# A change to a kernel

A Trainium2 kernel in Tile for eight cores. Each change is traced through the code before it is run; then its result is given, and at the end why.

## The inputs

From the reference program:

~~~python
kernel_name = 'mk_recurrent_d1_jaxref_r8_78caa7'
~~~

The reference program's inputs, by name, type and shape, before any split over the cores:

~~~text
L0_attn_hidden_states: bfloat16 [2, 1024, 512]
L0_attn_in_proj_w: bfloat16 [10304, 512]
L0_attn_conv_weight: bfloat16 [6144, 4]
L0_attn_conv_bias: bfloat16 [6144]
L0_attn_dt_bias: bfloat16 [64]
L0_attn_A_log: bfloat16 [64]
L0_attn_D: bfloat16 [64]
L0_attn_norm_weight: bfloat16 [4096]
L0_attn_out_proj_w: bfloat16 [512, 4096]
L0_ffn_lora_A: bfloat16 [8, 16, 512]
L0_ffn_lora_B: bfloat16 [8, 512, 16]
L0_ffn_W: bfloat16 [512, 512]
L0_ffn_bias: bfloat16 [512]
L0_ffn_lora_weights: bfloat16 [8]
~~~

## The kernel

This version passes the check below.

~~~python
from contextlib import ExitStack
import concourse.bass as bass
from concourse import mybir
from concourse.kernels.custom_comms.mesh import (
    tile_mesh_allgather_device,
    tile_mesh_reducescatter_device,
)
dt = mybir.dt
ALU = mybir.AluOpType
AF = mybir.ActivationFunctionType
BF = dt.bfloat16
F32 = dt.float32
ALL = ("core_a", "core_b", "hbm")
RG = [list(range(8))]
B, L, DM = 2, 1024, 512
NBLK, CPB, Q = 4, 4, 128
LOG_FLOOR = -87.0
NEG = -30000.0
def input_shard_spec():
    return {
        "L0_attn_dt_bias": (ALL,),
        "L0_attn_A_log": (ALL,),
        "L0_attn_D": (ALL,),
        "L0_attn_norm_weight": (ALL,),
        "L0_attn_out_proj_w": (None, ALL),
        "L0_ffn_lora_B": (None, ALL, None),
        "L0_ffn_W": (ALL, None),
        "L0_ffn_bias": (ALL,),
    }
def kernel(tc, ins, outs):
    nc = tc.nc
    V, S, G, T = nc.vector, nc.scalar, nc.gpsimd, nc.tensor
    X = ins["L0_attn_hidden_states"]
    W = ins["L0_attn_in_proj_w"]
    CW, CB_ = ins["L0_attn_conv_weight"], ins["L0_attn_conv_bias"]
    out = outs[0]
    pid = nc.partition_id()
    ET = mybir.EngineType
    with ExitStack() as es:
        cp = es.enter_context(tc.sbuf_pool(name="const", bufs=1))
        wp = es.enter_context(tc.sbuf_pool(name="work", bufs=2))
        kp = es.enter_context(tc.sbuf_pool(name="chunk", bufs=3))
        pmm = es.enter_context(tc.psum_pool(name="pmm", bufs=4))
        psm = es.enter_context(tc.psum_pool(name="psm", bufs=1))
        py = es.enter_context(tc.psum_pool(name="py", bufs=1))
        pos = es.enter_context(tc.psum_pool(name="pos", bufs=1))
        pto = es.enter_context(tc.psum_pool(name="pto", bufs=1))
        xs = [cp.tile([128, CPB, DM], BF, name=f"xs{n}") for n in range(NBLK)]
        xT = [cp.tile([128, CPB * 4, Q], BF, name=f"xT{n}") for n in range(NBLK)]
        wT = {nm: cp.tile([128, 4, r], BF, name=f"wT{nm}") for nm, r in (("c", 128), ("b", 128), ("x", 512), ("z", 512))}
        hb = cp.tile([128, 6, 2, 3 + L], BF, name="hb")
        Gt = cp.tile([128, 16, 128], BF, name="Gt")
        R = cp.tile([128, 8, CPB, 128], BF, name="R")
        ones = cp.tile([128, 128], BF, name="ones")
        mh = cp.tile([128, 4], F32, name="mh")
        ident = cp.tile([128, 128], BF, name="ident")
        triu = cp.tile([128, 128], BF, name="triu")
        tril = cp.tile([128, 128], BF, name="tril")
        diag = cp.tile([128, 4, 3, 128], BF, name="diag")
        gm = cp.tile([128, 63], BF, name="gm")
        wdf = cp.tile([128, 4, 72], BF, name="wdf")
        Aneg = cp.tile([128, 8], F32, name="Aneg")
        woT = cp.tile([128, 4, DM], BF, name="woT")
        xcol = cp.tile([128, 16, 64], BF, name="xcol")
        Sst = [cp.tile([128, 512], BF, name=f"Sst{i}") for i in range(2)]
        blk = [dict() for _ in range(NBLK)]
        ck = [dict() for _ in range(16)]
        def load_x(n, c0, c1, eng):
            b, hf = divmod(n, 2)
            eng.dma_start(out=xs[n][:, c0:c1],
                          in_=X[b, hf * 512 + c0 * 128:hf * 512 + c1 * 128, :].rearrange("(c p) d -> p c d", p=128))
        def load_wT(nm, off, rows):
            nc.sync.dma_start_transpose(wT[nm][:], W[bass.ds(pid * rows + off, rows), :])
        def small(name, shape, src, eng):
            t = cp.tile(shape, BF, name=name)
            eng.dma_start(out=t[:], in_=src)
            return t
        bc128 = lambda k, w: ins[k][:].unsqueeze(0).broadcast_to([128, w])
        def pool_diag():
            for bk in range(4):
                G.tensor_tensor(out=diag[:, bk], in0=ident[:].unsqueeze(1).broadcast_to([128, 3, 128]),
                                in1=cwx[:, bk, 1:4].unsqueeze(2).broadcast_to([128, 3, 128]), op=ALU.mult)
        def pool_mask():
            G.affine_select(out=gm[:], in_=ones[:, 0:63], compare_op=ALU.is_ge, fill=0.0, base=-2,
                            pattern=[[-2, 63]], channel_multiplier=1)
            for cmp, fill, base, pat, cm in (
                    (ALU.is_ge, 0.0, 0, [[0, 8], [1, 128]], -2),
                    (ALU.is_ge, 0.0, 1, [[0, 8], [-1, 128]], 2),
                    (ALU.not_equal, 1.0, -64, [[-1, 8], [0, 128]], 1),
                    (ALU.not_equal, 1.0, -72, [[-1, 8], [0, 128]], 1)):
                G.affine_select(out=R[:, :, 0, :], in_=R[:, :, 0, :], compare_op=cmp, fill=fill, base=base, pattern=pat, channel_multiplier=cm)
        def prep_small_weights():
            lbT = cp.tile([128, 64], BF, name="lbT")
            pl = psm.tile([128, 512], BF, name="psm")
            T.transpose(pl[:, 0:64], lbs[:].rearrange("o n r -> o (n r)"), ident[0:64, 0:64])
            S.copy(out=lbT[:], in_=pl[:, 0:64])
            pw = pmm.tile([128, 512], F32, name="pmm")
            pwv = pw[:, 0:288].rearrange("p (k o) -> p k o", k=4)
            for k in range(4):
                ks = slice(k * 128, (k + 1) * 128)
                T.matmul(pwv[:, k, 8:72], lhsT=wf_n[:, ks], rhs=ident[0:64, 0:64], start=True, stop=False)
                T.matmul(pwv[:, k, 8:72], lhsT=la_n[:, ks], rhs=lbT[:], start=False, stop=True)
                T.matmul(pwv[:, k, 0:8], lhsT=wdt_n[:, ks], rhs=ident[0:8, 0:8], start=True, stop=True)
            S.copy(out=wdf[:], in_=pwv)
        def ln_stats(n, cs):
            w = len(cs)
            st = wp.tile([128, w, 6], F32, name=f"st{w}")
            mv = wp.tile([128, w, 2], F32, name=f"mv{w}")
            rs = wp.tile([128, w], F32, name=f"rs{w}")
            for i, c in enumerate(cs):
                V.bn_stats(out=st[:, i], in_=xs[n][:, c])
                V.bn_aggr(out=mv[:, i], in_=st[:, i])
            V.tensor_scalar(out=rs[:], in0=mv[:, :, 1], scalar1=1e-5, scalar2=None, op0=ALU.add)
            G.tensor_tensor(out=rs[:], in0=rs[:], in1=mh[:, 0:w], op=ALU.pow)
            return n, cs, mv, rs
        def ln_apply(n, cs, mv, rs):
            for i, c in enumerate(cs):
                V.tensor_scalar(out=xs[n][:, c], in0=xs[n][:, c], scalar1=mv[:, i, 0:1], scalar2=rs[:, i:i + 1],
                                op0=ALU.subtract, op1=ALU.mult)
            c0, c1 = cs[0], cs[-1] + 1
            nc.sync.dma_start_transpose(xT[n][:, c0 * 4:c1 * 4], xs[n][:, c0:c1].rearrange("p c d -> p (c d)"))
        def xTk(n, k):
            return xT[n][:].rearrange("p (c k) t -> p c k t", k=4)[:, :, k, :]
        def dtffn(n):
            d = blk[n]
            d["v"] = cp.tile([128, CPB, 8], F32, name=f"dtv{n}")
            d["fpre"] = cp.tile([128, CPB, 64], F32, name=f"fpre{n}")
            p = psm.tile([128, 512], F32, name="psm")
            pv = p[:, 0:288].rearrange("p (c o) -> p c o", c=CPB)
            for c in range(CPB):
                for k in range(4):
                    T.matmul(pv[:, c, :], lhsT=xT[n][:, c * 4 + k, :], rhs=wdf[:, k, :], start=(k == 0), stop=(k == 3))
            V.tensor_tensor(out=d["v"][:], in0=pv[:, :, 0:8],
                            in1=dtb[:].unsqueeze(1).broadcast_to([128, CPB, 8]), op=ALU.add)
            V.tensor_tensor(out=d["fpre"][:], in0=pv[:, :, 8:72],
                            in1=fb[:].unsqueeze(1).broadcast_to([128, CPB, 64]), op=ALU.add)
        def nle():
            S.preload_act_table_set("natural_log_exp_and_others")
        def D_neg(n):
            d = blk[n]
            d["na"] = na = cp.tile([128, CPB, 8], F32, name=f"dtna{n}")
            V.scalar_tensor_tensor(out=na[:], in0=d["v"][:], scalar=-1.0, in1=d["v"][:], op0=ALU.mult, op1=ALU.min)
        def D_chain(n):
            d = blk[n]
            mk = lambda nm, t=F32: cp.tile([128, CPB, 8], t, name=f"{nm}{n}")
            v, na = d["v"], d["na"]
            S.activation(out=na[:], in_=na[:], func=AF.Exp)
            S.activation(out=na[:], in_=na[:], func=AF.Ln, bias=1.0)
            d["dt"] = dtp = mk("dtp")
            V.scalar_tensor_tensor(out=dtp[:], in0=v[:], scalar=0.0, in1=na[:], op0=ALU.max, op1=ALU.add)
            da = mk("da")
            V.tensor_tensor(out=da[:], in0=dtp[:], in1=Aneg[:].unsqueeze(1).broadcast_to([128, CPB, 8]), op=ALU.mult)
            V.tensor_scalar(out=da[:], in0=da[:], scalar1=LOG_FLOOR, scalar2=None, op0=ALU.max)
            d["dah"] = dah = cp.tile([128, 2, CPB, 8], BF, name=f"dah{n}")
            V.tensor_copy(out=dah[:, 0], in_=da[:])
            V.tensor_tensor(out=dah[:, 1], in0=da[:], in1=dah[:, 0], op=ALU.subtract)
            d["ldt"] = ldt = mk("ldt")
            V.tensor_scalar(out=ldt[:], in0=dtp[:], scalar1=1e-18, scalar2=None, op0=ALU.max)
        def D_ldt(n):
            S.activation(out=blk[n]["ldt"][:], in_=blk[n]["ldt"][:], func=AF.Ln)
        def D_cums(n):
            d = blk[n]
            p = psm.tile([128, 512], F32, name="psm")
            dah = d["dah"]
            W8 = CPB * 8
            for i, m in enumerate((triu, tril, ones)):
                for j in range(2):
                    T.matmul(p[:, i * W8:(i + 1) * W8], lhsT=m[:], rhs=dah[:, j].rearrange("p c h -> p (c h)"),
                             start=(j == 0), stop=(j == 1))
            cv = p[:, 0:W8].rearrange("p (c h) -> p c h", c=CPB)
            gs = Gt[:, n * CPB:(n + 1) * CPB]
            q = d["ldt"]
            V.scalar_tensor_tensor(out=q[:], in0=cv, scalar=-1.0, in1=q[:], op0=ALU.mult, op1=ALU.add)
            V.tensor_scalar(out=gs[:, :, 96:104], in0=cv, scalar1=-1.0, scalar2=None, op0=ALU.mult)
            V.scalar_tensor_tensor(out=gs[:, :, 104:112], in0=cv, scalar=-1.0, in1=gs[:, :, 96:104],
                                   op0=ALU.mult, op1=ALU.subtract)
            V.tensor_copy(out=gs[:, :, 64:72], in_=q[:])
            V.tensor_tensor(out=gs[:, :, 72:80], in0=q[:], in1=gs[:, :, 64:72], op=ALU.subtract)
            d["ewd"] = ewd = cp.tile([128, 3, CPB, 8], F32, name=f"ewd{n}")
            S.activation(out=ewd[:].rearrange("p a c h -> p (a c h)"), in_=p[:, 0:3 * W8], func=AF.Exp)
            d["wdt"] = wdt = cp.tile([128, CPB, 8], BF, name=f"wdt{n}")
            V.tensor_tensor(out=wdt[:], in0=ewd[:, 1], in1=d["dt"][:], op=ALU.mult)
            d["dec"] = dec = cp.tile([128, CPB, 8], BF, name=f"dec{n}")
            V.tensor_copy(out=dec[:], in_=ewd[:, 2])
        def segT(n):
            d = blk[n]
            p = psm.tile([128, CPB, 128], BF, name="psm")
            for c in range(CPB):
                T.transpose(p[:, c, :], Gt[:, n * CPB + c, :], ident[:])
            d["ls"] = ls = wp.tile([128, CPB, 128], BF, name="ls")
            V.tensor_copy(out=ls[:], in_=p[:])
            for i in range(2):
                nc.sync.dma_start(out=R[80 + i:81 + i], in_=ls[96 + 8 * i:104 + 8 * i])
            d["Lm"] = wp.tile([128, CPB, 8, 128], BF, name="Lm")
        def seg(n, q):
            d = blk[n]
            c, i = divmod(q, 2)
            p = pmm.tile([128, 512], F32, name="pmm")
            T.matmul(p[:].rearrange("p (h t) -> p h t", h=4), lhsT=d["ls"][0:82, c, :], rhs=R[0:82, i * 4:(i + 1) * 4, c, :],
                     start=True, stop=True)
            S.activation(out=d["Lm"][:, c, i * 4:(i + 1) * 4, :].rearrange("p h t -> p (h t)"), in_=p[:], func=AF.Exp)
        def inproj(n, i, eng=None):
            b, base = n // 2, (n % 2) * 512
            nm, col = ("x", i) if i < 4 else (("b", 0) if i == 4 else ("c", 0))
            p = pmm.tile([128, 512], F32, name="pmm")
            for k in range(4):
                T.matmul(p[:].rearrange("p (c t) -> p c t", c=CPB), lhsT=wT[nm][:, k, col * 128:(col + 1) * 128],
                         rhs=xTk(n, k), start=(k == 0), stop=(k == 3))
            o = hb[:, i, b, 3 + base:3 + base + 512]
            if eng is V:
                V.tensor_copy(out=o, in_=p[:])
            else:
                S.copy(out=o, in_=p[:])
        def tap0(n, bk):
            b, base = n // 2, (n % 2) * 512
            if "h0" not in blk[n]:
                blk[n]["h0"] = wp.tile([128, 4, 512], BF, name="h0")
            V.tensor_scalar(out=blk[n]["h0"][:, bk], in0=hb[:, bk, b, base:base + 512], scalar1=cwx[:, bk, 0:1],
                            scalar2=cbx[:, bk:bk + 1], op0=ALU.mult, op1=ALU.add)
        def convbc(n, i):
            b, base = n // 2, (n % 2) * 512
            w, bias = (cwB, cbB) if i == 4 else (cwC, cbC)
            blk[n][f"cv{i}"] = a = wp.tile([128, 512], F32, name=f"cacc{i}")
            for k in range(4):
                src = hb[:, i, b, base + k:base + k + 512]
                if k == 0:
                    V.tensor_scalar(out=a[:], in0=src, scalar1=w[:, 0:1], scalar2=bias[:], op0=ALU.mult, op1=ALU.add)
                else:
                    V.scalar_tensor_tensor(out=a[:], in0=src, scalar=w[:, k:k + 1], in1=a[:], op0=ALU.mult, op1=ALU.add)
        def silubc(n):
            d = blk[n]
            for i, nm in ((4, "Bch"), (5, "Cch")):
                d[nm] = t = wp.tile([128, CPB, 128], BF, name=nm)
                S.activation(out=t[:].rearrange("p c t -> p (c t)"), in_=d[f"cv{i}"][:], func=AF.Silu)
            d["g"] = g = wp.tile([128, CPB, 64], BF, name="g")
            S.activation(out=g[:], in_=d["fpre"][:], func=AF.Silu)
        def btok(n):
            d = blk[n]
            p = psm.tile([128, CPB, 128], BF, name="psm")
            for c in range(CPB):
                T.transpose(p[:, c, :], d["Bch"][:, c, :], ident[:])
            d["Btok"] = t = wp.tile([128, CPB, 128], BF, name="Btok")
            V.tensor_copy(out=t[:], in_=p[:])
        ph = lambda ap: ap.rearrange("s (p h) -> s p h", h=8)
        bc = lambda ap: ap.unsqueeze(1).broadcast_to([128, 64, 8])
        def convx(i):
            n, c = divmod(i, CPB)
            b, base = n // 2, (n % 2) * 512
            p = pmm.tile([128, 512], F32, name="pmm")
            pv = p[:].rearrange("s (p h) -> s h p", h=8)
            o = base + c * 128
            for bk in range(4):
                for k in range(4):
                    lt = blk[n]["h0"][:, bk, c * 128:(c + 1) * 128] if k == 0 else hb[:, bk, b, o + k:o + k + 128]
                    T.matmul(pv[:, 2 * bk:2 * bk + 2, :], lhsT=lt, rhs=ident[:] if k == 0 else diag[:, bk, k - 1, :],
                             start=(k == 0), stop=(k == 3))
            ck[i]["x"] = x = kp.tile([128, 512], BF, name="xc")
            S.activation(out=x[:], in_=p[:], func=AF.Silu)
        def zproj(i):
            n, c = divmod(i, CPB)
            p = pmm.tile([128, 512], F32, name="pmm")
            for k in range(4):
                T.matmul(p[:], lhsT=xT[n][:, c * 4 + k, :], rhs=wT["z"][:, k, :], start=(k == 0), stop=(k == 3))
            ck[i]["sz"] = sz = kp.tile([128, 512], BF, name="sz")
            S.activation(out=sz[:], in_=p[:], func=AF.Silu)
        def xD(i):
            e = ck[i]
            e["xD"] = y = kp.tile([128, 512], BF, name="xD")
            G.tensor_tensor(out=ph(y[:]), in0=ph(e["x"][:]), in1=bc(Db[:]), op=ALU.mult)
        def xw(i):
            n, c = divmod(i, CPB)
            if n % 2 == 1 and c == CPB - 1:
                return
            e = ck[i]
            e["xw"] = y = kp.tile([128, 512], BF, name="xw")
            G.tensor_tensor(out=ph(y[:]), in0=ph(e["x"][:]), in1=bc(blk[n]["wdt"][:, c, :]), op=ALU.mult)
        def cb(i):
            n, c = divmod(i, CPB)
            d, e = blk[n], ck[i]
            p = psm.tile([128, 512], F32, name="psm")
            T.matmul(p[:, 0:128], lhsT=d["Bch"][:, c, :], rhs=d["Cch"][:, c, :], start=True, stop=True)
            cbm = kp.tile([128, 128], BF, name="cbm")
            V.tensor_tensor(out=cbm[:], in0=p[:, 0:128], in1=triu[:], op=ALU.mult)
            M = d["Lm"][:, c]
            V.tensor_tensor(out=M, in0=M, in1=cbm[:].unsqueeze(1).broadcast_to([128, 8, 128]), op=ALU.mult)
        def yoff(i):
            n, c = divmod(i, CPB)
            e = ck[i]
            if n % 2 == 0 and c == 0:
                e["t2"] = e["xD"]
                return
            p = pos.tile([128, 512], F32, name="pos")
            T.matmul(p[:], lhsT=blk[n]["Cch"][:, c, :], rhs=Sst[n // 2][:], start=True, stop=True)
            t1 = kp.tile([128, 512], BF, name="t1")
            V.tensor_tensor(out=ph(t1[:]), in0=ph(p[:]), in1=bc(blk[n]["ewd"][:, 0, c, :]), op=ALU.mult)
            e["t2"] = t = kp.tile([128, 512], BF, name="t2")
            (V if i == 15 else G).tensor_tensor(out=t[:], in0=t1[:], in1=e["xD"][:], op=ALU.add)
        def state(i):
            n, c = divmod(i, CPB)
            e = ck[i]
            St = Sst[n // 2]
            if n % 2 == 1 and c == CPB - 1:
                return
            p = pos.tile([128, 512], F32, name="pos")
            T.matmul(p[:], lhsT=blk[n]["Btok"][:, c, :], rhs=e["xw"][:], start=True, stop=True)
            if n % 2 == 0 and c == 0:
                V.tensor_copy(out=St[:], in_=p[:])
            else:
                sd = kp.tile([128, 512], BF, name="sd")
                V.tensor_tensor(out=ph(sd[:]), in0=ph(St[:]), in1=bc(blk[n]["dec"][:, c, :]), op=ALU.mult)
                V.tensor_tensor(out=St[:], in0=p[:], in1=sd[:], op=ALU.add)
        def ydiag(i):
            n, c = divmod(i, CPB)
            e = ck[i]
            p = py.tile([128, 512], F32, name="py")
            pv = ph(p[:])
            xv = ph(e["x"][:])
            for h in range(8):
                T.matmul(pv[:, :, h], lhsT=blk[n]["Lm"][:, c, h, :], rhs=xv[:, :, h], start=True, stop=True)
            e["y"] = y = kp.tile([128, 512], BF, name="y")
            V.tensor_tensor(out=y[:].rearrange("s (h p) -> s p h", h=8), in0=pv, in1=ph(e["t2"][:]), op=ALU.add)
            e["yz"] = yz = kp.tile([128, 512], BF, name="yz")
            V.tensor_tensor(out=yz[:], in0=y[:], in1=e["sz"][:], op=ALU.mult)
        def ynorm(i):
            e = ck[i]
            sq = cp.tile([128, 512], BF, name="sq")
            ss = kp.tile([128, 1], F32, name="ss")
            S.activation(out=sq[:], in_=e["y"][:], func=AF.Square, accum_out=ss[:])
            V.tensor_scalar(out=ss[:], in0=ss[:], scalar1=1.0 / 512, scalar2=1e-5, op0=ALU.mult, op1=ALU.add)
            e["rr"] = rr = kp.tile([128, 1], F32, name="rr")
            G.tensor_tensor(out=rr[:], in0=ss[:], in1=mh[:, 0:1], op=ALU.pow)
        def yT(i):
            e = ck[i]
            p = pto.tile([128, 4, 128], BF, name="pto")
            for k in range(4):
                T.transpose(p[:, k, :], e["yz"][:, k * 128:(k + 1) * 128], ident[:])
            e["yT"] = t = kp.tile([128, 4, 128], BF, name="yT")
            V.tensor_copy(out=t[:], in_=p[:])
        def outp(i):
            e = ck[i]
            p = pto.tile([128, 512], F32, name="pto")
            for k in range(4):
                T.matmul(p[:], lhsT=e["yT"][:, k, :], rhs=woT[:, k, :], start=(k == 0), stop=(k == 3))
            j, o = piece_of[i]
            if o == 0:
                po_t[j] = wp.tile([128, len(pieces[j]), DM], BF, name="po")
            S.activation(out=po_t[j][:, o, :], in_=p[:], func=AF.Copy, scale=e["rr"][:])
        pieces = [range(0, 4), range(4, 8), range(8, 12), range(12, 15), range(15, 16)]
        piece_of = {}
        for j, r in enumerate(pieces):
            for i in r:
                piece_of[i] = (j, i - r[0])
        po_t = {}
        xch = {}
        def rscat(j):
            r = pieces[j]
            xch[j] = s = cp.tile([128, len(r), 64], BF, name=f"rsout{j}")
            tile_mesh_reducescatter_device(tc, s[:], po_t[j][:], "R p c (S f) -> S p c f", sizes={"S": 8}, replica_groups=RG)
        def gather(j):
            r = pieces[j]
            w = len(r)
            n, c0 = divmod(r[0], CPB)
            o = cp.tile([128, w, 64], BF, name=f"o{j}")
            V.tensor_tensor(out=o[:], in0=xch[j][:], in1=blk[n]["g"][:, c0:c0 + w], op=ALU.mult)
            V.tensor_tensor(out=o[:], in0=o[:], in1=xcol[:, r[0]:r[0] + w, :], op=ALU.add)
            f = wp.tile([128, w, 8, 64], BF, name="f")
            tile_mesh_allgather_device(tc, f[:], o[:], "R p c f -> S p c R f", replica_groups=RG)
            b, t0 = n // 2, (n % 2) * 512 + c0 * 128
            nc.sync.dma_start(out=out[b, t0:t0 + w * 128, :].rearrange("(c p) d -> p c d", p=128),
                              in_=f[:].rearrange("p c r f -> p c (r f)"))
        start = tc.manual_schedule(engines={ET.PE, ET.Activation, ET.Pool, ET.SP, ET.DVE})
        start.__enter__()
        load_x(0, 0, 2, nc.sync)
        load_x(0, 2, 4, nc.scalar)
        load_wT("c", 9216, 128)
        load_wT("b", 8192, 128)
        load_wT("x", 4096, 512)
        lb_n = small("lb_n", [64, 8, 16], ins["L0_ffn_lora_B"][:, :, :].rearrange("n o r -> o n r"), S)
        lw_b = small("lw_b", [64, 8], ins["L0_ffn_lora_weights"][:].unsqueeze(0).broadcast_to([64, 8]), S)
        wf_n = small("wf_n", [64, DM], ins["L0_ffn_W"][:, :], S)
        la_n = small("la_n", [128, DM], ins["L0_ffn_lora_A"][:, :, :].rearrange("n r d -> (n r) d"), S)
        wdt_n = small("wdt_n", [8, DM], W[bass.ds(pid * 8 + 10240, 8), :], S)
        load_x(1, 0, 4, nc.scalar)
        dtb = small("dtb", [128, 8], bc128("L0_attn_dt_bias", 8), S)
        alog = small("alog", [128, 8], bc128("L0_attn_A_log", 8), S)
        fb = small("fb", [128, 64], bc128("L0_ffn_bias", 64), S)
        cwC = small("cwC", [128, 4], CW[bass.ds(pid * 128 + 5120, 128), :], G)
        cbC = small("cbC", [128, 1], CB_[bass.ds(pid * 128 + 5120, 128)].unsqueeze(1), G)
        cwB = small("cwB", [128, 4], CW[bass.ds(pid * 128 + 4096, 128), :], G)
        V.memset(ones[:], 1.0)
        V.memset(mh[:], -0.5)
        V.memset(hb[:, :, :, 0:3], 0.0)
        V.memset(R[:, :, 0, :], NEG)
        V.memset(Gt[:].rearrange("p c k -> p (c k)").bitcast(dt.uint32), 0)
        V.memset(Gt[:, :, 80:82], -1.0)
        G.affine_select(out=ident[:], in_=ones[:], compare_op=ALU.is_equal, fill=0.0, base=0,
                        pattern=[[-1, 128]], channel_multiplier=1)
        cbB = small("cbB", [128, 1], CB_[bass.ds(pid * 128 + 4096, 128)].unsqueeze(1), G)
        cwx = small("cwx", [128, 4, 4], CW[bass.ds(pid * 512, 512), :].rearrange("(b p) k -> p b k", p=128), G)
        a = ln_stats(0, (0, 1))
        b_ = ln_stats(0, (2, 3))
        ln_apply(*a)
        ln_apply(*b_)
        load_wT("z", 0, 512)
        lbs = cp.tile([64, 8, 16], BF, name="lbs")
        V.scalar_tensor_tensor(out=lbs[:], in0=lb_n[:], scalar=2.0,
                               in1=lw_b[:].unsqueeze(2).broadcast_to([64, 8, 16]), op0=ALU.mult, op1=ALU.mult)
        G.affine_select(out=triu[:], in_=ones[:], compare_op=ALU.is_ge, fill=0.0, base=0,
                        pattern=[[1, 128]], channel_multiplier=-1)
        G.affine_select(out=tril[:], in_=ones[:], compare_op=ALU.is_gt, fill=0.0, base=0,
                        pattern=[[-1, 128]], channel_multiplier=1)
        pool_mask()
        l1 = ln_stats(1, (0, 1, 2, 3))
        nle()
        V.tensor_scalar(out=Aneg[:], in0=alog[:], scalar1=80.0, scalar2=None, op0=ALU.min)
        prep_small_weights()
        S.activation(out=Aneg[:], in_=Aneg[:], func=AF.Exp)
        inproj(0, 5)
        V.tensor_copy(out=Gt[:, :, 0:63], in_=gm[:].unsqueeze(1).broadcast_to([128, 16, 63]))
        V.tensor_scalar(out=Aneg[:], in0=Aneg[:], scalar1=-1.0, scalar2=None, op0=ALU.mult)
        dtffn(0)
        D_neg(0)
        inproj(0, 4)
        ln_apply(*l1)
        load_x(2, 0, 4, nc.sync)
        load_x(3, 0, 4, nc.sync)
        D_chain(0)
        inproj(0, 0)
        D_ldt(0)
        cbx = small("cbx", [128, 4], CB_[bass.ds(pid * 512, 512)].rearrange("(b p) -> p b", p=128), G)
        convbc(0, 5)
        inproj(0, 1)
        D_cums(0)
        for c in range(1, CPB):
            V.tensor_copy(out=R[:, :, c, :], in_=R[:, :, 0, :])
        inproj(0, 2)
        segT(0)
        nc.sync.dma_start_transpose(woT[:], ins["L0_attn_out_proj_w"][:, :])
        inproj(0, 3)
        pool_diag()
        dtffn(1)
        D_neg(1)
        convbc(0, 4)
        Db = small("Db", [128, 8], bc128("L0_attn_D", 8), nc.sync)
        nw = small("nw", [128, 4], ins["L0_attn_norm_weight"][:].rearrange("(b p) -> p b", p=128), nc.sync)
        for b in range(2):
            nc.sync.dma_start(out=xcol[:, b * 8:(b + 1) * 8, :],
                              in_=X[b, :, bass.ds(pid * 64, 64)].rearrange("(c p) o -> p c o", p=128))
        inproj(1, 5)
        D_chain(1)
        inproj(1, 4)
        D_ldt(1)
        seg(0, 0)
        seg(0, 1)
        for bk in range(4):
            tap0(0, bk)
        seg(0, 2)
        D_cums(1)
        inproj(1, 0)
        seg(0, 3)
        seg(0, 4)
        inproj(1, 1)
        seg(0, 5)
        seg(0, 6)
        seg(0, 7)
        silubc(0)
        l2 = ln_stats(2, (0, 1, 2, 3))
        start.__exit__(None, None, None)
        es.enter_context(tc.manual_schedule(engines={ET.PE, ET.Activation, ET.Pool, ET.SP, ET.DVE}))
        fill = {0: [(1, 2)], 1: [(1, 3)], 2: [(2, 5)], 3: [(2, 4), (2, 0)],
                4: [(2, 1)], 5: [(2, 2)], 6: [(2, 3)], 7: [(3, 5), (3, 4)],
                8: [(3, 0)], 9: [(3, 1)], 10: [(3, 2)], 11: [(3, 3)]}
        for s in range(18):
            n, c = divmod(s, CPB)
            i, j, k = s, s - 1, s - 2
            A = i < 16
            Bc = 0 <= j < 16
            Cc = 0 <= k < 16
            nx = n + 1 if A and n + 1 < NBLK else None
            nd = n + 2 if A and n + 2 < NBLK else None
            fl = fill.get(s, [])
            ex = nx is not None and c == 3
            if A:
                convx(i)
                if c == 0:
                    btok(n)
                cb(i)
                xD(i)
            if ex:
                zproj(i)
                silubc(nx)
                nle()
                sg = [(lambda q=q: seg(nx, q)) for q in range(8)]
            else:
                sg = []
            pop = lambda m: [sg.pop(0)() for _ in range(min(m, len(sg)))]
            pop(2)
            if Bc:
                yoff(j)
                pop(1)
                ydiag(j)
            if A:
                xw(i)
            if ex and nd:
                D_neg(nd)
                D_chain(nd)
            pop(1)
            if Bc:
                state(j)
            if Cc:
                yT(k)
            for q in fl[:1]:
                inproj(*q, eng=V if ex else None)
            if A and not ex:
                zproj(i)
            pop(1)
            if ex and nd:
                D_ldt(nd)
            if Cc:
                outp(k)
            pop(1)
            if Bc:
                ynorm(j)
            if ex and nd:
                D_cums(nd)
            pop(1)
            for q in fl[1:]:
                inproj(*q, eng=V if ex else None)
            pop(1)
            if nx:
                if c == 1:
                    convbc(nx, 5)
                if c == 2:
                    segT(nx)
                    convbc(nx, 4)
                if c == 3:
                    for bk in range(4):
                        tap0(nx, bk)
            if nd and c == 2:
                dtffn(nd)
            if s == 0:
                ln_apply(*l2)
                for q in range(4):
                    V.tensor_scalar(out=woT[:, q, :], in0=woT[:, q, :], scalar1=nw[:, q:q + 1], scalar2=None, op0=ALU.mult)
                l3 = ln_stats(3, (0, 1, 2, 3))
            if s == 1:
                ln_apply(*l3)
            if Cc:
                for jj, r in enumerate(pieces):
                    if jj < 4:
                        if k == r[-1]:
                            rscat(jj)
                        if k == r[-1] + 1:
                            gather(jj)
        rscat(4)
        gather(4)
~~~

## The check

Each version is built for the chip and then run in the instruction-level simulator with its race detector on. The run must end, and the outputs must be finite and agree with the reference within bounds. A version can fail by a data race, a semaphore race, a deadlock, NaN or inf, wrong values, a read of memory that it has not written, or a refusal by the build. The simulator fills memory that was never written with NaN and refuses most reads of bytes that still belong to an earlier tile. Tile gives a tile its slot at its first write; tiles of one tag take their slots in the order in which the code first writes them, while other ready work may be reordered; a deadlock over slots is found when the kernel is built.

## Change 1, to the kernel above

~~~diff
--- before.py
+++ after.py
@@ -217,11 +217,13 @@
                 blk[n]["h0"] = wp.tile([128, 4, 512], BF, name="h0")
             V.tensor_scalar(out=blk[n]["h0"][:, bk], in0=hb[:, bk, b, base:base + 512], scalar1=cwx[:, bk, 0:1],
                             scalar2=cbx[:, bk:bk + 1], op0=ALU.mult, op1=ALU.add)
-        def convbc(n, i):
+        def convbc(n, i, ks=range(4)):
             b, base = n // 2, (n % 2) * 512
             w, bias = (cwB, cbB) if i == 4 else (cwC, cbC)
-            blk[n][f"cv{i}"] = a = wp.tile([128, 512], F32, name=f"cacc{i}")
-            for k in range(4):
+            if 0 in ks:
+                blk[n][f"cv{i}"] = wp.tile([128, 512], F32, name=f"cacc{i}")
+            a = blk[n][f"cv{i}"]
+            for k in ks:
                 src = hb[:, i, b, base + k:base + k + 512]
                 if k == 0:
                     V.tensor_scalar(out=a[:], in0=src, scalar1=w[:, 0:1], scalar2=bias[:], op0=ALU.mult, op1=ALU.add)
@@ -293,8 +295,14 @@
             T.matmul(p[:], lhsT=blk[n]["Cch"][:, c, :], rhs=Sst[n // 2][:], start=True, stop=True)
             t1 = kp.tile([128, 512], BF, name="t1")
             V.tensor_tensor(out=ph(t1[:]), in0=ph(p[:]), in1=bc(blk[n]["ewd"][:, 0, c, :]), op=ALU.mult)
+            if not (n % 2 == 1 and c == CPB - 1):
+                e["sd"] = sd = kp.tile([128, 512], BF, name="sd")
             e["t2"] = t = kp.tile([128, 512], BF, name="t2")
             (V if i == 15 else G).tensor_tensor(out=t[:], in0=t1[:], in1=e["xD"][:], op=ALU.add)
+        def sdec(i):
+            n, c = divmod(i, CPB)
+            if "sd" in ck[i]:
+                V.tensor_tensor(out=ph(ck[i]["sd"][:]), in0=ph(Sst[n // 2][:]), in1=bc(blk[n]["dec"][:, c, :]), op=ALU.mult)
         def state(i):
             n, c = divmod(i, CPB)
             e = ck[i]
@@ -306,9 +314,7 @@
             if n % 2 == 0 and c == 0:
                 V.tensor_copy(out=St[:], in_=p[:])
             else:
-                sd = kp.tile([128, 512], BF, name="sd")
-                V.tensor_tensor(out=ph(sd[:]), in0=ph(St[:]), in1=bc(blk[n]["dec"][:, c, :]), op=ALU.mult)
-                V.tensor_tensor(out=St[:], in0=p[:], in1=sd[:], op=ALU.add)
+                V.tensor_tensor(out=St[:], in0=p[:], in1=e["sd"][:], op=ALU.add)
         def ydiag(i):
             n, c = divmod(i, CPB)
             e = ck[i]
@@ -317,6 +323,10 @@
             xv = ph(e["x"][:])
             for h in range(8):
                 T.matmul(pv[:, :, h], lhsT=blk[n]["Lm"][:, c, h, :], rhs=xv[:, :, h], start=True, stop=True)
+            e["p"] = pv
+        def ysum(i):
+            e = ck[i]
+            pv = e["p"]
             e["y"] = y = kp.tile([128, 512], BF, name="y")
             V.tensor_tensor(out=y[:].rearrange("s (h p) -> s p h", h=8), in0=pv, in1=ph(e["t2"][:]), op=ALU.add)
             e["yz"] = yz = kp.tile([128, 512], BF, name="yz")
@@ -470,6 +480,7 @@
         fill = {0: [(1, 2)], 1: [(1, 3)], 2: [(2, 5)], 3: [(2, 4), (2, 0)],
                 4: [(2, 1)], 5: [(2, 2)], 6: [(2, 3)], 7: [(3, 5), (3, 4)],
                 8: [(3, 0)], 9: [(3, 1)], 10: [(3, 2)], 11: [(3, 3)]}
+        bcw = ([(5, (0, 1, 2))], [(5, (3,)), (4, (0, 1))], [(4, (2, 3))], [])
         for s in range(18):
             n, c = divmod(s, CPB)
             i, j, k = s, s - 1, s - 2
@@ -480,62 +491,59 @@
             nd = n + 2 if A and n + 2 < NBLK else None
             fl = fill.get(s, [])
             ex = nx is not None and c == 3
+            sg = [(lambda q=q: seg(nx, q)) for q in range(8)] if ex else []
+            pop = lambda m: [sg.pop(0)() for _ in range(min(m, len(sg)))]
+            if Bc:
+                yoff(j)
+                ydiag(j)
             if A:
-                convx(i)
                 if c == 0:
                     btok(n)
                 cb(i)
+                convx(i)
+                xw(i)
                 xD(i)
+            if Bc:
+                sdec(j)
+                ysum(j)
+                state(j)
             if ex:
                 zproj(i)
-                silubc(nx)
                 nle()
-                sg = [(lambda q=q: seg(nx, q)) for q in range(8)]
-            else:
-                sg = []
-            pop = lambda m: [sg.pop(0)() for _ in range(min(m, len(sg)))]
-            pop(2)
-            if Bc:
-                yoff(j)
-                pop(1)
-                ydiag(j)
-            if A:
-                xw(i)
+            if Cc:
+                yT(k)
+            if nx:
+                for q in bcw[c]:
+                    convbc(nx, *q)
+                if c in (1, 2):
+                    tap0(nx, c - 1)
             if ex and nd:
                 D_neg(nd)
                 D_chain(nd)
-            pop(1)
-            if Bc:
-                state(j)
-            if Cc:
-                yT(k)
-            for q in fl[:1]:
-                inproj(*q, eng=V if ex else None)
             if A and not ex:
                 zproj(i)
+            if Cc:
+                outp(k)
+            if Bc:
+                ynorm(j)
             pop(1)
             if ex and nd:
                 D_ldt(nd)
-            if Cc:
-                outp(k)
-            pop(1)
-            if Bc:
-                ynorm(j)
+            for q in fl[:1]:
+                inproj(*q, eng=V if ex else None)
+            pop(2)
             if ex and nd:
                 D_cums(nd)
-            pop(1)
+            pop(2)
             for q in fl[1:]:
                 inproj(*q, eng=V if ex else None)
-            pop(1)
-            if nx:
-                if c == 1:
-                    convbc(nx, 5)
-                if c == 2:
-                    segT(nx)
-                    convbc(nx, 4)
-                if c == 3:
-                    for bk in range(4):
-                        tap0(nx, bk)
+            pop(8)
+            if ex:
+                tap0(nx, 2)
+                tap0(nx, 3)
+            if nx and c == 2:
+                segT(nx)
+                silubc(nx)
             if nd and c == 2:
                 dtffn(nd)
             if s == 0:
~~~

### Trace

1. The diff, in order.
- `convbc` gains `ks`; the `cacc{i}` tile (work pool, 2 slots) is made only when 0 is in `ks`.
- `yoff` names the `sd` tile (chunk pool, 3 slots); new `sdec` writes it; `state` only reads `e["sd"]`.
- `ydiag` keeps its matmuls and stores `pv` (tag `py`, 1 bank); new `ysum` does `y` and `yz`.
- `bcw` splits the B/C convolutions over c = 0, 1, 2.
- The loop body is reordered: `yoff(j)`, `ydiag(j)` first; `cb` before `convx`; `xw` before `xD`; `tap0` spread over c = 1, 2, 3; `silubc(nx)` moves from c = 3 to the end of c = 2; seg pops move.

2. Are all four taps of each convolution still done, in order and once? `bcw[0]` gives i=5 taps 0,1,2; `bcw[1]` gives 5 tap 3 and 4 taps 0,1; `bcw[2]` gives 4 taps 2,3. The tile is made at tap 0 in both cases, and `a = blk[n][f"cv{i}"]` finds it later. The startup calls `convbc(0, 5)` and `convbc(0, 4)` use the default range. At s = 16, 17 `nx` is None, so `bcw` is not used. The taps are complete.

3. Are the sources written before the earlier reads?
- nx=1: `inproj(1, 5)`, `(1, 4)`, `(1, 0)`, `(1, 1)` are in startup; tap0 at s=1, 2 reads banks 0, 1. `(1,2)`, `(1,3)` come at s=0, 1, and tap0 2, 3 at s=3.
- nx=2: conv 5 from s=4, filled at s=2; conv 4 from s=5, filled at s=3. tap0(2,0) at s=5 (filled s=3), tap0(2,1) at s=6 (filled s=4); banks 2, 3 at s=7 (filled s=5, 6).
- nx=3: `7: [(3, 5), (3, 4)]` precedes s=8. tap0(3,0) at s=9 (filled s=8), tap0(3,1) at s=10 (filled s=9). At s=11 `fl[:1]` is `(3, 3)` and stands before `tap0(nx, 3)`.
Every source has a writer earlier in the code, so Tile has a read-after-write edge for it.

4. Slots of the tiles now born sooner. `h0` for nx=2 is first written at s=5; its slot held h0 of block 0, last read by `convx(3)` at s=3. For nx=3 at s=9 the old reader is `convx(7)` at s=7. `cacc5` for nx=2 at s=4 replaces block 0's, read in the startup `silubc(0)`. Each earlier tile has its last read before the new write.

5. `silubc(nx)` at c=2 writes `Bch`, `Cch`, `g`. For nx=2 at s=6: `Bch` of block 0 is last read in `cb(3)` at s=3, `Cch` in `yoff(3)` at s=4. For nx=3 at s=10: `cb(7)` at s=7, `yoff(7)` at s=8. Inputs: `fpre` of 2 comes from `dtffn(2)` at s=2 and of 3 from `dtffn(3)` at s=6; both `cv` tiles end just earlier in the same step. These close.

6. What of `g`? Two slots: g(0) startup, g(1) at s=2, g(2) at s=6. The last read of g(0) is in `gather(0)`, `in1=blk[n]["g"][:, c0:c0 + w]`, which runs when k == 4, i.e. at the end of s=6, after `silubc(2)` in the code. Before the change `silubc(2)` stood at s=7. So g(2)'s first write must wait for a read that stands later in the code. The same holds at s=10 with g(3) and `gather(1)`, k == 8. Does this close a cycle?

7. Follow it with each engine's order fixed by `tc.manual_schedule`. At s=6 ScalarE stops at `S.activation(out=g[:], ...)`. VectorE must reach the first multiply of `gather(0)`. Between them in code are `dtffn(3)` (TensorE matmuls into `psm`, two VectorE adds) and no rscat, since k=4 is no piece end. `dtffn(3)` needs `psm` freed by `segT(2)`'s VectorE copy, xT[3] and `wdf`; no ScalarE work after the stop. VectorE's earlier work at s=6 needs the ScalarE part of `ynorm(5)`, with those of `convx(6)`, `zproj(6)` and `outp(4)` ahead of it on ScalarE: all stand before `silubc`.
The multiply also needs `xch[0]`, from `rscat(0)` at the end of s=5, whose input `po` was finished by `outp(3)` at s=5, ahead of the stop on ScalarE. On other cores the same send is likewise issued at s=5. The wait therefore points from ScalarE to VectorE only and ends. The collective helper's body is not printed; its calls precede the stop in code.

8. Same at s=10: g(3) waits for `gather(1)`, which needs `rscat(1)` of s=9 and `outp(7)` at s=9. `dtffn` is skipped there because `nd` is None. No cycle. A scheduler that placed all engines in one global code order would stick here; the printed lines name engine orders only. This remains the weakest point.

9. The `sd` path. `yoff` returns early for j=0, 8, with no `sd`; `sdec` skips, and `state` takes the copy branch. For j=7, 15 no `sd` is named and `state` returns. For j=1: `sdec` reads Sst[0], written by `state(0)` at s=1, and `state(1)` writes it after. The `yoff` matmul read of St is ordered against that write by Tile. At j=4, n=1, c=0: `sd` exists, Sst[0] carries on. `dec` for block n comes from `D_cums(n)`, long before. Values are as before.

10. `py` and `pos`. `ydiag(j)` fills the one `py` bank; `ysum(j)` reads it in the same step, and the next `ydiag` follows it. Between them TensorE uses `psm` and `pmm`, not `py`. `ysum` needs t2 from GpSimd, whose add stands before `xw(i)` and needs only t1, issued earlier on VectorE. For j=0 t2 is xD(0), from s=0. `pos` in `yoff` is read by t1 before `state` takes it. No circular wait. `ysum` has one PSUM input and one SBUF input, unchanged and legal.

11. Chunk tiles at 3 slots: x, xD, xw, sz have at most i and j live; yz has j and k live (`ysum(j)` before `yT(k)`); rr of k has its last read in `outp(k)`, before `ynorm(j)` writes. At most two each. Fits.

12. The ex step, s=3. Order on ScalarE: Silu of convx, Silu of zproj, `nle()`, D_chain, outp, ynorm, seg(0), `D_ldt(2)`, seg(1), seg(2), the Exp of `D_cums(2)`, later segs. `pop(1)`, 2, 2, 8 cover all eight segs, whose `ls` and R rows come from `segT(1)` at s=2. `cb(4)` at s=4 reads Lm after all. `silubc(nx)` no longer stands beside `nle`, and the Trainium skill says a load is placed before each activation that needs one, so tables cannot go wrong. `pmm` with four banks: inproj copies on VectorE, segs on ScalarE; `D_cums` on VectorE waits for `D_ldt`, already ahead on ScalarE. It drains.

13. `cb` before `convx` at c=0: `btok(n)` and `cb` need Bch/Cch of the former block's c=2 and Lm of its c=3. At s=0 they come from startup. Closed.

14. Weighing: no new tag, no missing writer, no altered arithmetic. The riskiest new access is g(2) written ahead of `gather(0)`'s read; it closes because `rscat(0)` and `outp(3)` at s=5 need nothing after the ScalarE stop. The forecast is a pass, with a slot deadlock at build as the chief alternative.

Verdict before the run: it passes the check (chance of passing: 70 in 100).

### Result

The version passed the check.

## Why change 1 passed

A near version read memory that it had not written, or went out of bounds:

~~~text
concourse.bass_interp.WorkerFailure: Worker process crashed during simulation: 1 (exit code 1), 2 (exit code 1), 4 (exit code 1), 5 (exit code 1), 6 (exit code 1), 7 (exit code 1), 8 (exit code 1)
Worker 1 raised RuntimeError: Attempt to read data for sbuf tensor hb_137 (id: 18) accessed memory that's partially uninitialized
(The other workers' errors are in this exception's `raised`, and on stderr.)
~~~

From that version to this one:

~~~diff
--- before.py
+++ after.py
@@ -516,7 +516,6 @@
                 for q in bcw[c]:
                     convbc(nx, *q)
-                if c in (1, 2, 3):
-                    for bk in ((0,), (1,), (2, 3))[c - 1]:
-                        tap0(nx, bk)
+                if c in (1, 2):
+                    tap0(nx, c - 1)
             if ex and nd:
                 D_neg(nd)
@@ -540,4 +539,7 @@
                 inproj(*q, eng=V if ex else None)
             pop(8)
+            if ex:
+                tap0(nx, 2)
+                tap0(nx, 3)
             if nx and c == 2:
                 segT(nx)
~~~

The easiest break is the early read of `hb` at s=11. `fill` has `11: [(3, 3)]`, so `inproj(3, 3)` first writes `hb[:, 3, 1, 515:1027]` in that step. `tap0(3, 3)` reads `hb[:, 3, 1, 512:1024]`. Here `for q in fl[:1]:` and its `inproj` come before `if ex:` with `tap0(nx, 2)` and `tap0(nx, 3)`, so the writer comes first in the code and Tile can order the read behind it.

The near version called `tap0` for banks `(2, 3)` beside `convbc`, ahead of `fl[:1]`. Columns 512 to 514 already came from `inproj(2, 3)`; the other 509 had no earlier writer. That fits "hb_137 ... partially uninitialized". The message names no instruction, but the two versions differ only in where the taps of banks 2 and 3 stand, and no other moved read lacks its source: `(3, 2)` is filled at s=10, and for nx=1 and 2 banks 2 and 3 are filled by s=1 and s=6. The earlier `tap0(nx, c - 1)` calls read banks 0 and 1, each filled a step or more before.

The deciding rule is the message's: a VectorE read of unwritten SBUF, such as `tap0`'s, is refused. In the original kernel `tap0` stood after all `inproj` calls of the step.

On a chip. No chip run of this version is shown, and a pass in the simulator leaves that open.

The trace in hindsight. Step 3 decided it: "At s=11 `fl[:1]` is `(3, 3)` and stands before `tap0(nx, 3)`" is the line the near version lacked. Step 14 nevertheless named `g` as the riskiest access, while the near run points to `hb`.

Step 5 is false in "both `cv` tiles end just earlier in the same step": `cv5` gets tap 3 from `bcw[1]`, at c=1, one step before `silubc`; only `cv4` ends at c=2. The conclusion stands.

Step 10 is false in saying that the add for t2 on GpSimd "needs only t1": it also reads `e["xD"]`, which GpSimd wrote one step earlier, and at i = 15 the add runs on VectorE. Its conclusion stands too.

The doubt of steps 6 to 8, a slot cycle when g(2) waits for `gather(0)` and g(3) for `gather(1)`, is settled by the pass: none was found at build. Step 7 rested on the unprinted collective helper.

To carry over. When a read is moved within a software-pipelined step, find the trip on which its producer is issued in that same step, here bank 3 at s=11, and check that the producer still comes first in the code.
